# A change to a kernel

A Trainium2 kernel in Tile. Each change is traced through the code before it is run; then its result is given, and at the end why.

## The inputs

From the reference program:

~~~python
kernel_name = 'mk_sandwich_d1_jaxref_r4_96e569'
~~~

The reference program's inputs, by name, type and shape:

~~~text
L0_attn_hidden_states: float32 [16, 512, 512]
L0_attn_Wq: float32 [512, 512]
L0_attn_bq: float32 [512]
L0_attn_Wk: float32 [512, 512]
L0_attn_bk: float32 [512]
L0_attn_Wv: float32 [512, 512]
L0_attn_bv: float32 [512]
L0_attn_Wo: float32 [512, 512]
L0_attn_bo: float32 [512]
L0_ffn_gate_w: float32 [1408, 512]
L0_ffn_up_w: float32 [1408, 512]
L0_ffn_down_w: float32 [512, 1408]
L0_ffn_gate_s: float32 [1408]
L0_ffn_up_s: float32 [1408]
L0_ffn_down_s: float32 [512]
~~~

## The kernel

This version passes the check below.

~~~python
from collections import defaultdict
from contextlib import ExitStack
import concourse.bass as bass
import concourse.tile as tile
from concourse import mybir
from concourse.bass import ts
from concourse.masks import make_identity
from concourse._compat import with_exitstack
FP = mybir.dt.float32
FR = mybir.dt.float32r
AF = mybir.ActivationFunctionType
ALU = mybir.AluOpType
AX = mybir.AxisListType
EPS = 1e-5
BIG = 1e30
P = 128
T = 512
C = 512
DH = 16
H = C // DH
W = DH + 1
NB = T // P
NC = C // P
NG = H // 4
WIDTH = H * W + 32 - W + 1
STEPS = 6
MM = 1.0
TR = 0.15
M1 = 0.27
S_SETS = [[(3, 0, 512)], [(0, 384, 128), (2, 0, 384)], [(1, 0, 256)]]
S_DIAG = [(384, 512), (256, 512), (128, 256)]
ST_SETS = [[(0, 0, 512)], [(3, 0, 128), (1, 128, 384)], [(2, 0, 256)]]
class InOrder:
    def __init__(self, tc, engine):
        self.tc, self.engine = tc, engine
    def __getattr__(self, name):
        f = getattr(self.engine, name)
        def call(*args, **kwargs):
            return self.tc.keep_in_program_order(f(*args, **kwargs))
        return call
class Block:
    def __init__(self, tc, ctx, a):
        self.tc, self.a = tc, a
        nc = self.nc = tc.nc
        self.pe = InOrder(tc, nc.tensor)
        self.dve = InOrder(tc, nc.vector)
        self.act = InOrder(tc, nc.scalar)
        self.pool = InOrder(tc, nc.gpsimd)
        self.sp = InOrder(tc, nc.sync)
        self.B = a["x"].shape[0]
        self.F = a["wd"].shape[0]
        self.NF = self.F // P
        pool = lambda name, **k: ctx.enter_context(tc.tile_pool(name=name, **k))
        self.const = pool("const", bufs=1)
        self.work = pool("work", bufs=2)
        self.small = pool("small", bufs=5)
        self.dram = pool("dram", bufs=1, space=bass.MemoryType.DRAM)
        self.ps_s = pool("ps_s", bufs=1, space=bass.MemoryType.PSUM)
        self.ps_t = pool("ps_t", bufs=1, space=bass.MemoryType.PSUM)
        self.ps_av = pool("ps_av", bufs=1, space=bass.MemoryType.PSUM)
        self.ps_d = pool("ps_d", bufs=3, space=bass.MemoryType.PSUM)
        self.todo = defaultdict(list)
        self.step = 0
        self.exact = False
        for name in "xts xns xnts x1s x2ts ks qs mxs nms pts avs ots ocs rcs wts hts wfs yas xrs pieces".split():
            setattr(self, name, {})
        self.constants()
    def tile(self, shape, tag, bufs=None, pool=None, dtype=FP):
        kw = {} if bufs is None else {"bufs": bufs}
        return (pool or self.work).tile(shape, dtype, tag=tag, name=tag, **kw)
    def psum(self, name):
        return self.ps_d.tile([P, 512], FP, tag="d", name=name)
    def later(self, steps, f, *args):
        self.todo[self.step + steps].append((f, args))
    def constants(self):
        nc, a, con = self.nc, self.a, self.const
        for tb in range(NB):
            self.load_x(0, tb, ("x", "xr")[tb // 2], 2)
        ncol = sum(n for _, n in a["cols"][1])
        cols = con.tile([P, ncol], FP, tag="cols", name="cols")
        self.sp.dma_start(out=cols, in_=a["cols"][0])
        self.col, at = {}, 0
        for name, n in a["cols"][1]:
            self.col[name] = cols[:, at : at + n]
            at += n
        turn = con.tile([P, 2, T], FP, tag="turn", name="turn")
        self.cos, self.sin = turn[:, 0, :], turn[:, 1, :]
        nc.scalar.dma_start(out=turn, in_=a["turn"])
        for half in range(2):
            self.load_w(0, "q", half)
        for tb in range(NB):
            self.load_x(1, tb, "x1", 4)
        for half in range(2):
            self.load_w(0, "k", half)
        self.ident = con.tile([P, P], FP, tag="ident", name="ident")
        make_identity(nc, self.ident)
        self.neghalf = con.tile([P, 1], FP, tag="neghalf", name="neghalf")
        nc.gpsimd.memset(self.neghalf, -0.5)
        self.row = {}
        for name in ("bo", "dscale"):
            self.row[name] = con.tile([P, C], FP, tag=name, name=name)
            nc.scalar.dma_start(out=self.row[name], in_=a[name].partition_broadcast(P))
        self.gh = con.tile([P, self.NF], FP, tag="gh", name="gh")
        self.gu = con.tile([P, self.NF], FP, tag="gu", name="gu")
        self.mask = con.tile([P, 2 * P], FP, tag="mask", name="mask")
        nc.gpsimd.memset(self.mask, 0.0)
        for i in range(2):
            m = self.mask[:, ts(i, P)]
            nc.gpsimd.affine_select(
                out=m, in_=m, compare_op=ALU.is_ge, fill=-BIG, base=0, pattern=[[-1, P]], channel_multiplier=1
            )
        self.v17 = []
        for i in range(2):
            t = con.tile([P, NB, WIDTH], FP, tag=f"v17_{i}", name=f"v17_{i}")
            nc.gpsimd.memset(t, 0.0)
            nc.gpsimd.memset(t[:, :, DH : H * W : W], 1.0)
            self.v17.append(t)
        self.one = con.tile([P, P], FR, tag="one", name="one")
        nc.vector.memset(self.one.bitcast(FP), 1.0)
        self.qd, self.kd, self.od, self.rd = [], [], [], []
        for par in range(2):
            for c in range(NC):
                self.qd.append(self.dram.tile([P, 2, T], FP, tag=f"qd{par}{c}", name="qd"))
                self.kd.append(self.dram.tile([2, P, T], FP, tag=f"kd{par}{c}", name="kd"))
                self.od.append(self.dram.tile([8 * 32, T], FP, tag=f"od{par}{c}", name="od"))
                self.rd.append(self.dram.tile([8, T], FP, tag=f"rd{par}{c}", name="rd"))
        self.wgs = self.dram.tile([self.NF, P, 2, NC, P], FP, tag="wgs", name="wgs")
        self.wds = self.dram.tile([self.F, C], FP, tag="wds", name="wds")
        self.wd = con.tile([P, self.NF, C], FR, tag="wd", name="wd")
        self.xn1 = self.dram.tile([P, NC, T], FP, tag="xn1", name="xn1")
        self.odd = con.tile([P, 2 * self.NF], FP, tag="odd", name="odd")
        self.flag = con.tile([1, 1], mybir.dt.int32, tag="flag", name="flag")
        self.ones = con.tile([P, 1], FP, tag="ones", name="ones")
        nc.vector.memset(self.ones, 1.0)
    def load_checks(self):
        a, n = self.a, 2 * NC * P
        ht = self.tile([P, self.NF, T], "ht", bufs=1).rearrange("p f t -> p (f t)")
        xl = self.tile([P, NC, T], "xntfl", bufs=1).rearrange("p c t -> p (c t)")
        places = [ht[:, ts(i, n)] for i in range(self.NF * T // n)] + [xl[:, ts(i, n)] for i in range(NC * T // n)]
        small = [tag for tag, k in (("oc", 4), ("q2", 3), ("kh", 3), ("kl", 3)) for _ in range(k)]
        self.wgu0, self.wd0 = [], []
        def load(f):
            w = places.pop() if 3 <= f < self.NF - 1 else self.tile([P, n], "wf", bufs=3)
            self.sp.dma_start(out=w, in_=a["wgu"][f].rearrange("p w c j -> p (w c j)"))
            self.wgu0.append(w)
        for f in range(self.NF - 1):
            load(f)
        for f in range(self.NF):
            tag = small.pop()
            w = self.tile([P, C], tag, bufs=4 if tag == "oc" else 3)
            self.sp.dma_start(out=w, in_=a["wd"][ts(f, P), :])
            self.wd0.append(w)
        self.load_last = lambda: load(self.NF - 1)
    def check_weights(self):
        def check(i, w, r):
            self.act.copy(r, w)
            self.dve.scalar_tensor_tensor(w, w, 1.0, r, ALU.mult, ALU.not_equal, accum_out=self.odd[:, i : i + 1])
        def gate_up(f):
            if f == 1:
                self.load_last()
            w = self.wgu0[f]
            check(f, w, self.tile(list(w.shape), "pt", bufs=4, dtype=FR))
        def down(f):
            check(self.NF + f, self.wd0[f], self.wd[:, f, :])
        def total():
            n = self.small.tile([P, 1], FP, tag="ln_ve", name="odd_sum")
            self.dve.reduce_sum(out=n, in_=self.odd, axis=AX.X)
            p = self.psum("pm")
            self.pe.matmul(p[0:1, 0:1], n, self.ones, start=True, stop=True)
            self.dve.tensor_copy(self.flag, p[0:1, 0:1])
        return [lambda f=f, g=g: g(f) for g in (gate_up, down) for f in range(self.NF)] + [total]
    def load_x(self, b, tb, tag="x", bufs=2):
        t = self.tile([P, C], tag, bufs=bufs)
        self.sp.dma_start(out=t, in_=self.a["x"][b, ts(tb, P), :])
        self.xts[b, tb] = t
    def load_w(self, b, name, half):
        t = self.tile([P, NC, C // 2] if name in "qk" else [P, NC // 2, C], "w", bufs=4)
        self.sp.dma_start(out=t, in_=self.a["w" + name][half])
        self.wts[b, name, half] = t
    def load_xn1(self):
        t = self.xnts["a", 1] = self.tile([P, NC, T], "xnta", bufs=1)
        self.sp.dma_start(out=t, in_=self.xn1)
    def stats(self, src):
        st = self.small.tile([P, 6], FP, tag="ln_st", name="ln_st")
        mv = self.small.tile([P, 2], FP, tag="ln_mv", name="ln_mv")
        ve = self.small.tile([P, 1], FP, tag="ln_ve", name="ln_ve")
        rstd = self.small.tile([P, 1], FP, tag="ln_rstd", name="ln_rstd")
        shift = self.small.tile([P, 1], FP, tag="ln_sh", name="ln_sh")
        self.dve.bn_stats(out=st, in_=src)
        self.dve.bn_aggr(out=mv, in_=st)
        self.dve.tensor_scalar_add(ve, mv[:, 1:2], EPS)
        self.pool.tensor_tensor(rstd, ve, self.neghalf, ALU.pow)
        self.pool.tensor_scalar(shift, mv[:, 0:1], rstd, -1.0, ALU.mult, ALU.mult)
        return rstd, shift
    def scaled(self, out, src, mr):
        self.act.activation(out, src, AF.Identity, bias=mr[1], scale=mr[0])
    def turn(self, tiles, key, tb, to, big):
        st = {}
        def go(c):
            if c == 0:
                st["p"] = self.psum("px")
            self.pe.transpose(st["p"][:, ts(c, P)], tiles[key, tb][:, ts(c, P)], self.ident)
            if c == NC - 1:
                del tiles[key, tb]
                p = st["p"].rearrange("p (c t) -> p c t", c=NC)
                if big == "xntf" and self.exact:
                    if tb == 0:
                        to[key] = [self.tile([P, NC, T], big + i, bufs=1, dtype=FR) for i in ("", "l")]
                    hi, lo = (t[:, :, ts(tb, P)] for t in to[key])
                    self.act.copy(hi, p)
                    self.dve.tensor_tensor(lo, p, hi, ALU.subtract)
                    return
                if tb == 0:
                    to[key] = self.tile([P, self.NF if big == "ht" else NC, T], big, bufs=1)[:, 0:NC, :]
                self.act.copy(to[key][:, :, ts(tb, P)], p)
        return [(TR, lambda c=c: go(c)) for c in range(NC)]
    def product(self, name, n, lhs, rhs, tail, cost=MM):
        st = {}
        def go(i):
            if i == 0:
                st["p"] = self.psum(name)
            self.pe.matmul(st["p"], lhs(i), rhs(i), start=(i == 0), stop=(i == n - 1))
            if i == n - 1:
                tail(st["p"])
        return [(cost, lambda i=i: go(i)) for i in range(n)]
    def norm_1(self, b, tb):
        xt = self.xts.pop((b, tb))
        mr = self.stats(xt)
        def rest():
            xn = self.tile([P, C], "xn", bufs=2)
            self.scaled(xn, xt, mr)
            self.xns[("a", b), tb] = xn
            if tb + 2 < NB:
                self.load_x(b, tb + 2)
        return rest
    def v_block(self, b, tb):
        def tail(p):
            self.act.copy(
                self.v17[b % 2][:, tb, 0 : H * W].rearrange("p (h w) -> p h w", w=W)[:, :, 0:DH],
                p.rearrange("p (h d) -> p h d", d=DH),
            )
        return self.product("pv", NC, lambda c: self.xnts["a", b][:, c, ts(tb, P)], lambda c: self.wts[b, "v", c // 2][:, c % 2, :], tail)
    def fold_bias(self):
        bo = self.row["bo"]
        def tail(p):
            self.dve.tensor_tensor(bo, p, bo, ALU.add)
        return self.product(
            "po",
            NC,
            lambda c: self.col["bv"][:, c : c + 1].to_broadcast([P, P]),
            lambda c: self.wts[-1, "o", c // 2][:, c % 2, :],
            tail,
        )
    def qk_block(self, b, name, c):
        bias = self.col["b" + name]
        st = {}
        def tail(p):
            ya = st["a"] = self.tile([P, T], "ya", bufs=1)
            ys = st["s"] = self.tile([P, T], "ys", bufs=1)
            for h in range(2):
                i, o = slice(64 * h, 64 * h + 64), slice(64 - 64 * h, 128 - 64 * h)
                self.act.activation(ys[o, :], p[i, :], AF.Identity, bias=bias[i, c : c + 1])
            self.dve.scalar_tensor_tensor(ya, p, bias[:, c : c + 1], self.cos, ALU.add, ALU.mult)
            self.pool.tensor_tensor(ys, ys, self.sin, ALU.mult)
        def rest():
            ya, ys = st["a"], st["s"]
            self.dve.tensor_tensor(ya, ya, ys, ALU.add)
            hi, lo = st["y"] = [self.tile([P, T], n, bufs=2, dtype=FR) for n in ("yh", "yl")]
            self.act.copy(hi, ya)
            self.pool.tensor_tensor(lo, ya, hi, ALU.subtract)
        def store():
            i = (b % 2) * NC + c
            for part, y in enumerate(st["y"]):
                if name == "q":
                    d = self.qd[i][:, part, :].rearrange("(h r) t -> h r t", r=DH)
                else:
                    d = self.kd[i][part].rearrange("(h r) t -> h r t", r=DH)
                for h in range(2):
                    self.sp.dma_start(out=d[:, 8 * h : 8 * h + 8, :], in_=y[64 * h : 64 * h + 64, :].bitcast(FP))
        return self.product(
            "p" + name, NC, lambda i: self.wts[b, name, c // 2][:, i, ts(c % 2, P)], lambda i: self.xnts["a", b][:, i, :], tail
        ), rest, store
    def o_block(self, b, tb):
        st = {}
        def tail(p):
            x1 = st["x1"] = self.tile([P, C], "x1", bufs=4)
            self.dve.tensor_tensor(x1, p, self.row["bo"], ALU.add)
            st["mr"] = self.stats(x1)
        def rest_1():
            x1 = self.x1s[b, tb] = st["x1"]
            self.scaled(x1, x1, st["mr"])
            self.pool.tensor_tensor(x1, x1, self.xrs.pop((b, tb)), ALU.add)
            if tb + 2 < NB:
                self.load_xr(b, tb + 2)
        def rest_2():
            st["mr"] = self.stats(st["x1"])
        def rest_3():
            xn = self.tile([P, C], "xn", bufs=2)
            self.scaled(xn, st["x1"], st["mr"])
            self.xns[("f", b), tb] = xn
        return self.product(
            "po", NC, lambda c: self.ocs[b, c][:, ts(tb, P)], lambda c: self.wts[b, "o", c // 2][:, c % 2, :], tail
        ), rest_1, rest_2, rest_3
    def load_xr(self, b, tb):
        t = self.tile([P, C], "xr", bufs=2)
        self.sp.dma_start(out=t, in_=self.a["x"][b, ts(tb, P), :])
        self.xrs[b, tb] = t
    def load_wf(self, b, f):
        if self.exact:
            t = self.tile([P, 2, NC, P], "wf", bufs=3, dtype=FR)
            self.sp.dma_start(out=t.bitcast(FP), in_=self.wgs[f])
        else:
            t = self.tile([P, 2, NC, P], "wf", bufs=3)
            self.sp.dma_start(out=t, in_=self.a["wgu"][f])
        self.wfs[b, f] = t
    def gate_up(self, b, f):
        st = {}
        def tail_g(p):
            st["g"] = p
            sg = st["sg"] = self.tile([P, T], "sg", bufs=2)
            self.act.activation(sg, p, AF.Tanh, scale=self.gh[:, f : f + 1])
            self.dve.scalar_tensor_tensor(sg, sg, 1.0, p, ALU.add, ALU.mult)
        def tail_u(p):
            if f == 0:
                self.hts[b] = self.tile([P, self.NF, T], "ht", bufs=1)
            self.dve.scalar_tensor_tensor(self.hts[b][:, f, :], p, self.gu[:, f : f + 1], st["sg"], ALU.mult, ALU.mult)
        if self.exact:
            x = lambda i: self.xnts["f", b][i % 2][:, i // 2, :]
            w = lambda k: (lambda i: self.wfs[b, f][:, k, i // 2, :])
            g = self.product("pg", 2 * NC, w(0), x, tail_g, M1)
            return g + self.product("pu", 2 * NC, w(1), x, tail_u, M1)
        x = lambda c: self.xnts["f", b][:, c, :]
        g = self.product("pg", NC, lambda c: self.wfs[b, f][:, 0, c, :], x, tail_g)
        u = self.product("pu", NC, lambda c: self.wfs[b, f][:, 1, c, :], x, tail_u)
        return g + u
    def down(self, b, tb):
        st = {}
        def tail(p):
            y = st["y"] = self.tile([P, C], "y", bufs=2)
            self.dve.tensor_tensor(y, p, self.row["dscale"], ALU.mult)
            st["mr"] = self.stats(y)
        def rest():
            y = st["y"]
            self.scaled(y, y, st["mr"])
            self.pool.tensor_tensor(y, y, self.x1s.pop((b, tb)), ALU.add)
        def store():
            self.sp.dma_start(out=self.a["out"][b, ts(tb, P), :], in_=st["y"])
        if self.exact:
            return self.product(
                "pd",
                2 * self.NF,
                lambda i: self.pieces[b, tb, i // 8][i % 2][:, i // 2 % 4, :],
                lambda i: self.wd[:, i // 2, :],
                tail,
                M1,
            ), rest, store
        return self.product(
            "pd", self.NF, lambda f: self.hts[b][:, f, ts(tb, P)], lambda f: self.wd[:, f, :], tail
        ), rest, store
    def split(self, b, tb, k):
        n = min(4, self.NF - 4 * k)
        h = self.hts[b][:, 4 * k : 4 * k + n, ts(tb, P)]
        hi, lo = (self.tile([P, 4, P], i, bufs=2, dtype=FR) for i in ("hh", "hl"))
        self.act.copy(hi[:, 0:n, :], h)
        self.pool.tensor_tensor(lo[:, 0:n, :], h, hi[:, 0:n, :], ALU.subtract)
        self.pieces[b, tb, k] = hi, lo
    @staticmethod
    def merge(items, f, after, key=None):
        items.append(("after", after, f, key))
    @staticmethod
    def laid(items):
        out, waiting = [], []
        for item in items:
            if item[0] == "after":
                waiting.append([*item[1:]])
                continue
            if item[0] == "need":
                for w in [w for w in waiting if w[2] == item[1]]:
                    out.append((0, w[1]))
                    waiting.remove(w)
                continue
            out.append(item)
            for w in waiting:
                w[0] -= item[0]
            for w in [w for w in waiting if w[0] <= 0]:
                out.append((0, w[1]))
                waiting.remove(w)
        return out + [(0, w[1]) for w in waiting]
    def dense(self, b):
        L = []
        nxt, old = b + 1 < self.B, b >= 1
        o, bn = b - 1, b + 1
        do = lambda f, *args: L.append((0, lambda: f(*args)))
        def qk(name, c):
            items, rest, store = self.qk_block(bn, name, c)
            L.extend(items)
            self.merge(L, rest, 3)
            self.merge(L, store, 5.5)
        if nxt:
            for tb in range(NB):
                L += self.v_block(bn, tb)
            for c in range(NC):
                if c < 2:
                    do(self.load_w, o, "o", c)
                qk("q", c)
                if c % 2:
                    do(self.load_w, bn, "k", c // 2)
        elif b < self.B:
            L.append((28 * MM, lambda: None))
        if not nxt:
            for half in range(2):
                do(self.load_w, o, "o", half)
        later = []
        if old:
            do(self.load_xr, o, 0)
            do(self.load_xr, o, 1)
            for tb in range(NB):
                items, *rests = self.o_block(o, tb)
                L += items
                for r, k in zip(rests, (3.5, 6.5, 9.5)):
                    if r is rests[2] and tb >= 2:
                        later.append(r)
                    else:
                        self.merge(L, r, k, ("f", tb))
        for c in range(NC):
            if old:
                if c < 2:
                    do(self.load_wf, o, c)
                L.append(("need", ("f", c)))
                L += self.turn(self.xns, ("f", o), c, self.xnts, "xntf")
                if c < 2:
                    self.merge(L, later[c], 5, ("f", c + 2))
            if nxt:
                qk("k", c)
        return L
    def load_group(self, n):
        b, g = divmod(n, NG)
        i, rows = (b % 2) * NC + g // 2, slice(64 * (g % 2), 64 * (g % 2) + 64)
        q = self.tile([P, T], "q2", bufs=3, dtype=FR)
        self.sp.dma_start(out=q.bitcast(FP), in_=self.qd[i][rows, :, :].rearrange("r i t -> (r i) t"))
        ks = []
        for part, tag in enumerate(("kh", "kl")):
            t = self.tile([P, T], tag, bufs=3, dtype=FR)
            k = self.kd[i][part, rows, :].unsqueeze(1).to_broadcast([64, 2, T])
            self.sp.dma_start(out=t.bitcast(FP), in_=k)
            ks.append(t)
        self.qs[n], self.ks[n] = q, ks
    def scores(self, n, m, i):
        third, pair = divmod(i, 2)
        ps = pm = None
        todo = []
        if 0 <= n < self.B * NG:
            ps = self.ps_t.tile([P, 2, T], FP, tag="st", name="st")
            q, ks, mx = self.qs[n], self.ks[n], self.mxs[n]
            for jj in range(2):
                j = 32 * (2 * pair + jj)
                r, r2 = slice(j, j + 32), slice(j, j + 2)
                todo.append([])
                for kb, at, w in ST_SETS[third]:
                    out, x = ps[:, jj, at : at + w], q[r, T - w : T]
                    todo[-1] += [
                        (out, ks[0][r, ts(kb, P)], x, True, False),
                        (out, ks[1][r, ts(kb, P)], x, False, False),
                        (out, self.one[r2, :], mx[r2, T - w : T], False, True),
                    ]
        if 0 <= m < self.B * NG:
            if n < 0 and i % 2:
                pm = self.ps_t.tile([P, 2, T], FP, tag="st", name="st")
            else:
                pm = self.ps_s.tile([P, 2, T], FP, tag="s", name="s")
            q, ks = self.qs[m], self.ks[m]
            for jj in range(2):
                j = 32 * (2 * (1 - pair) + jj)
                r = slice(j, j + 32)
                todo.append([])
                for qb, at, w in S_SETS[third]:
                    out, x = pm[:, jj, at : at + w], q[r, ts(qb, P)]
                    todo[-1] += [(out, x, ks[0][r, 0:w], True, False), (out, x, ks[1][r, 0:w], False, True)]
        for i in range(max((len(t) for t in todo), default=0)):
            for t in todo:
                if i < len(t):
                    out, l, r, first, last = t[i]
                    self.pe.matmul(out, l, r, start=first, stop=last)
        if ps is not None:
            self.weights(n, third, pair, ps)
        if pm is not None:
            self.maxima(m, third, 1 - pair, pm)
    def maxima(self, m, third, pair, s):
        if m not in self.nms:
            self.nms[m] = self.tile([P, 4, NB], "nm", bufs=2)
        nm = self.nms[m]
        blocks = S_SETS[third]
        first, last = S_DIAG[third]
        diag = s[:, :, first:last]
        mask = self.mask[:, 0 : last - first].unsqueeze(1).to_broadcast([P, 2, last - first])
        self.dve.tensor_tensor(diag, diag, mask, ALU.add)
        for qb, at, w in blocks:
            self.dve.tensor_reduce(
                out=nm[:, 2 * pair : 2 * pair + 2, qb], in_=s[:, :, at : at + w], axis=AX.X, op=ALU.max, negate=True
            )
    def turn_maxima(self, m):
        p = self.psum("pm")
        self.pe.transpose(p[0:16, 0:P], self.nms.pop(m).rearrange("p j b -> p (j b)"), self.ident)
        hi, lo = [self.tile([16, P], i, bufs=1, dtype=FR) for i in ("nmh", "nml")]
        self.act.copy(hi, p[0:16, 0:P])
        self.dve.tensor_tensor(lo, p[0:16, 0:P], hi, ALU.subtract)
        mx = self.mxs[m] = self.tile([P, T], "mx", bufs=2, dtype=FR)
        def put():
            for i, t in enumerate((hi, lo)):
                self.sp.dma_start(out=mx[i:P:32, :].bitcast(FP), in_=t.bitcast(FP))
        self.later(1, put)
    def weights(self, n, third, pair, ps):
        pt = self.tile([P, 2, T], "pt", bufs=4)
        w = sum(w for _, _, w in ST_SETS[third])
        self.act.activation(pt[:, :, :w], ps[:, :, :w], AF.Exp, scale=0.25)
        if len(ST_SETS[third]) == 2:
            d = pt[:, :, 0 : 2 * P]
            pat = [[0, 2], [0, 2], [1, P]]
        else:
            d = pt[:, :, 0:P]
            pat = [[0, 2], [1, P]]
        self.pool.affine_select(out=d, in_=d, compare_op=ALU.is_ge, fill=0.0, base=0, pattern=pat, channel_multiplier=-1)
        self.pts[n, third, pair] = pt
    def values(self, n, third):
        b, g = divmod(n, NG)
        if third == 0:
            self.avs[n] = self.ps_av.tile([P, T], FP, tag="av", name="av")
        av = self.avs[n]
        for kb, at, w in ST_SETS[third]:
            for j in range(4):
                h = 4 * g + j
                self.pe.matmul(
                    av[32 * j : 32 * j + 32, T - w : T],
                    self.v17[b % 2][:, kb, h * W : h * W + 32],
                    self.pts[n, third, j // 2][:, j % 2, at : at + w],
                    start=(kb == 0),
                    stop=(third == 2),
                )
        for pair in range(2):
            del self.pts[n, third, pair]
        if third == 2:
            del self.ks[n], self.qs[n], self.mxs[n]
            ot = self.tile([P, T], "ot", bufs=1)
            self.act.copy(ot, self.avs.pop(n))
            i = (b % 2) * NC + g // 2
            self.later(1, lambda: self.sp.dma_start(out=self.od[i][P * (g % 2) : P * (g % 2) + P, :], in_=ot))
            if g % 2:
                self.later(2, self.sums, b, g // 2)
    def sums(self, b, c):
        i = (b % 2) * NC + c
        od = self.od[i].rearrange("(h w) t -> h w t", w=32)
        s = self.tile([P, 32], "sum", bufs=2)
        self.sp.dma_start(out=s, in_=od[:, DH, :].rearrange("h (u t) -> h u t", t=32))
        oc = self.ocs[b, c] = self.tile([P, T], "oc", bufs=4)
        self.sp.dma_start(out=oc, in_=od[:, 0:DH, :])
        self.later(1, self.sums_2, b, c, s)
    def sums_2(self, b, c, s):
        i = (b % 2) * NC + c
        self.dve.reciprocal(s, s)
        self.sp.dma_start(out=self.rd[i].rearrange("h (u t) -> h u t", t=32), in_=s)
        rc = self.tile([P, T], "xr", bufs=2)
        self.sp.dma_start(out=rc, in_=self.rd[i].unsqueeze(1).to_broadcast([8, DH, T]))
        self.later(2, lambda: self.pool.tensor_tensor(self.ocs[b, c], self.ocs[b, c], rc, ALU.mult))
    def run_list(self, L, steps):
        L = self.laid(L)
        total = sum(c for c, _ in L)
        done, i = 0.0, 0
        for s in range(steps):
            goal = total * (s + 1) / steps
            while i < len(L) and (done + L[i][0] / 2 < goal or s == steps - 1):
                L[i][1]()
                done += L[i][0]
                i += 1
            yield
    def ffn_list(self, o, nxt2):
        L = []
        do = lambda f, *args: L.append((0, lambda: f(*args)))
        NK = (self.NF + 3) // 4
        for f in range(self.NF if o is not None else 0):
            if f + 2 < self.NF:
                do(self.load_wf, o, f + 2)
            L += self.gate_up(o, f)
            if self.exact and (f % 4 == 3 or f == self.NF - 1):
                do(self.split, o, 0, f // 4)
            if nxt2 is not None:
                if 3 <= f < 7:
                    do(self.load_w, nxt2, "vq"[(f - 3) // 2], (f - 3) % 2)
                elif 7 <= f < 9:
                    do(self.load_x, nxt2, f - 7)
        if o is None:
            for tb in range(2):
                do(self.load_x, nxt2, tb)
            for k in range(4):
                do(self.load_w, nxt2, "vq"[k // 2], k % 2)
        for tb in range(NB):
            if nxt2 is not None:
                st = {}
                def first(tb=tb, st=st):
                    st["rest"] = self.norm_1(nxt2, tb)
                do(first)
                self.merge(L, lambda st=st: st["rest"](), 4, ("a", tb))
            if o is not None:
                items, rest, store = self.down(o, tb)
                if self.exact and tb + 1 < NB:
                    for k in range(NK):
                        L += items[8 * k : 8 * k + 8]
                        do(self.split, o, tb + 1, k)
                else:
                    L += items
                self.merge(L, rest, 4)
                self.merge(L, store, 8)
            if nxt2 is not None:
                L.append(("need", ("a", tb)))
                L += self.turn(self.xns, ("a", nxt2), tb, self.xnts, "xnta")
        return L
    def one_step(self, work, n, i):
        for f, args in self.todo.pop(self.step, []):
            f(*args)
        third, pair = divmod(i, 2)
        if i == 0 and n + 2 < self.B * NG:
            self.load_group(n + 2)
        self.scores(n, n + 2 if third >= 1 else n + 1, i)
        if i == 2 and 0 <= n + 1 < self.B * NG:
            self.turn_maxima(n + 1)
        for t, at in ((0, 3), (1, 5), (2, 7)):
            k, j = divmod(at, STEPS)
            if j == i and 0 <= n - k < self.B * NG:
                self.values(n - k, t)
        next(work, None)
        self.step += 1
    def front(self):
        nc = self.nc
        self.load_checks()
        checks = self.check_weights()
        def check(n):
            for _ in range(min(n, len(checks) - 1)):
                checks.pop(0)()
        def norm(b, tb):
            xt = self.xts.pop((b, tb))
            mr = self.stats(xt)
            def rest():
                xn = self.xns[("a", b), tb] = self.tile([P, C], "xn", bufs=2)
                if b == 0:
                    self.dve.tensor_scalar(xn, xt, mr[0], mr[1], ALU.mult, ALU.add)
                else:
                    self.scaled(xn, xt, mr)
            return rest
        def turn(b, tb):
            for _, f in self.turn(self.xns, ("a", b), tb, self.xnts, ("xnta", "xntf")[b]):
                f()
        rest = None
        for tb in range(NB):
            now = norm(0, tb)
            if tb:
                rest()
                turn(0, tb - 1)
            rest = now
        rest()
        turn(0, NB - 1)
        r = [norm(1, 0), norm(1, 1)]
        check(1)
        for f in r:
            f()
        rests = []
        for name in "qk":
            for c in range(NC):
                items, rest, store = self.qk_block(0, name, c)
                for _, f in items[:2]:
                    f()
                for f in rests:
                    f()
                for _, f in items[2:]:
                    f()
                rests = [rest, store]
                if name == "q":
                    if c < 2:
                        turn(1, c)
                        r = norm(1, c + 2)
                        check(1)
                        r()
                    else:
                        turn(1, c)
                check(2)
            if name == "q":
                for half in range(2):
                    self.load_w(0, "v", half)
            else:
                self.sp.dma_start(out=self.xn1, in_=self.xnts["a", 1])
        for f in rests:
            f()
        check(len(checks))
        nc.vector.tensor_scalar_mul(self.gh, self.col["gs"], 0.5)
        nc.vector.tensor_tensor(self.gu, self.gh, self.col["us"], ALU.mult)
        for tb in range(NB):
            for _, f in self.v_block(0, tb):
                f()
            if tb == 2:
                checks.pop(0)()
        self.wts[1, "v", 0], self.wts[1, "v", 1] = self.wts[0, "v", 0], self.wts[0, "v", 1]
        for tb in range(2):
            for _, f in self.v_block(1, tb):
                f()
    def first_list(self):
        L = []
        do = lambda f, *args: L.append((0, lambda: f(*args)))
        do(self.load_xn1)
        for half in range(2):
            do(self.load_w, 1, "v", half)
        for tb in range(2, NB):
            L += self.v_block(1, tb)
        for half in range(2):
            do(self.load_w, 1, "q", half)
        for tb in range(2):
            do(self.load_x, 2, tb)
        def qk(name, c):
            items, rest, store = self.qk_block(1, name, c)
            L.extend(items)
            self.merge(L, rest, 3)
            self.merge(L, store, 5.5)
        for c in range(NC):
            if c < 2:
                do(self.load_w, -1, "o", c)
            qk("q", c)
            if c % 2:
                do(self.load_w, 1, "k", c // 2)
        for c in range(NC):
            st = {}
            def first(c=c, st=st):
                st["rest"] = self.norm_1(2, c)
            do(first)
            self.merge(L, lambda st=st: st["rest"](), 2, ("a", c))
            qk("k", c)
            L.append(("need", ("a", c)))
            L += self.turn(self.xns, ("a", 2), c, self.xnts, "ht")
        L += self.fold_bias()
        for k in range(4):
            do(self.load_w, 2, "vq"[k // 2], k % 2)
        if self.exact:
            for f in range(self.NF):
                L.insert(16 + 6 * f, (0, lambda f=f: self.sp.dma_start(out=self.wgs[f], in_=self.a["wgu"][f])))
        return L
    def run(self):
        self.front()
        odd = self.nc.values_load(self.flag, min_val=0, max_val=1 << 22)
        kept = {k: v.copy() for k, v in vars(self).items() if isinstance(v, dict)}
        with self.tc.If(odd == 0) as arm:
            self.exact = True
            self.batches()
            self.flush()
        vars(self).update(kept)
        with arm.Else():
            self.exact = False
            self.step = 0
            self.sp.dma_start(out=self.wds, in_=self.a["wd"])
            self.wd = self.wd.bitcast(FP)
            self.sp.dma_start(out=self.wd, in_=self.wds.rearrange("(f p) c -> p f c", p=P))
            self.batches()
    def flush(self):
        for k in sorted(self.todo):
            for f, args in self.todo.pop(k):
                f(*args)
    def batches(self):
        B = self.B
        work = self.run_list(self.first_list(), 56)
        self.load_group(0)
        for n, i0 in ((-2, 2), (-1, 0)):
            for i in range(i0, STEPS):
                self.one_step(work, n, i)
        for b in range(B):
            if b:
                L = self.dense(b) + self.ffn_list(b - 1, b + 2 if b + 2 < B else None)
                work = self.run_list(L, NG * STEPS)
            for g in range(NG):
                for i in range(STEPS):
                    self.one_step(work, b * NG + g, i)
        for i in range(STEPS + 2):
            self.one_step(iter(()), B * NG + i // STEPS, i % STEPS)
        for _, f in self.laid(self.dense(B) + self.ffn_list(B - 1, None)):
            f()
@with_exitstack
def kernel_body(ctx, tc, **a):
    Block(tc, ctx, a).run()
def rope_table(np):
    frame, gamma = 144, 0.5
    theta = np.float32(10000.0) ** (-np.arange(0, DH, 2, dtype=np.float32) / np.float32(DH))
    place = np.arange(T)
    temporal = np.floor((place // frame) * gamma)
    angle = sum((p.astype(np.float32)[:, None] * theta).astype(np.float64) for p in (place, temporal))
    cos = np.tile(np.cos(angle).T, (16, 1))
    sin = np.tile(np.sin(angle).T, (8, 1))
    return cos.astype(np.float32), np.concatenate([-sin, sin]).astype(np.float32)
def kernel(**inputs):
    import numpy as np
    import concourse.bacc as bacc
    from concourse.bass_utils import run_bass_kernel_spmd
    a = {k: np.asarray(v) for k, v in inputs.items()}
    x = a["L0_attn_hidden_states"]
    ins, cols = {"x": x}, {}
    order = np.arange(C).reshape(NC, 8, 2, DH // 2).transpose(0, 2, 1, 3).reshape(-1)
    for w in "qkvo":
        m, v = a[f"L0_attn_W{w}"].T, a[f"L0_attn_b{w}"]
        if w in "qk":
            ins[f"w{w}"] = m[:, order].reshape(NC, P, 2, C // 2).transpose(2, 1, 0, 3)
        else:
            ins[f"w{w}"] = m.reshape(2, NC // 2, P, C).transpose(0, 2, 1, 3)
        if w == "o":
            ins["bo"] = v
        else:
            cols[f"b{w}"] = (v[order] if w in "qk" else v).reshape(NC, P).T
    g, u = (a[f"L0_ffn_{n}_w"].reshape(-1, P, NC, P).transpose(0, 3, 2, 1) for n in ("gate", "up"))
    ins["wgu"] = np.stack([g, u], 2)
    ins["wd"] = a["L0_ffn_down_w"].T
    cols["gs"] = a["L0_ffn_gate_s"].reshape(-1, P).T
    cols["us"] = a["L0_ffn_up_s"].reshape(-1, P).T
    ins["cols"] = np.concatenate(list(cols.values()), 1)
    ins["dscale"] = a["L0_ffn_down_s"]
    ins["turn"] = np.stack(rope_table(np), 1)
    nc = bacc.Bacc("TRN2", target_bir_lowering=False, num_devices=1, dynamic_dma_scratch_size=1024)
    arrays, args = {}, {}
    for name, v in ins.items():
        v = np.ascontiguousarray(v)
        arrays[f"in_{name}"] = v
        args[name] = nc.dram_tensor(f"in_{name}", v.shape, mybir.dt.from_np(v.dtype), kind="ExternalInput").ap()
    args["cols"] = args["cols"], [(name, v.shape[1]) for name, v in cols.items()]
    out = nc.dram_tensor("out_0", x.shape, FP, kind="ExternalOutput").ap()
    with tile.TileContext(nc) as tc:
        kernel_body(tc, **args, out=out)
    r = run_bass_kernel_spmd(nc, [arrays], core_ids=[0])
    return r.results[0]["out_0"]
~~~

## The check

Each version is built for the chip and then run in the instruction-level simulator with its race detector on. The run must end, and the outputs must be finite and agree with the reference within bounds. A version can fail by a data race, a semaphore race, a deadlock, NaN or inf, wrong values, a read of memory that it has not written, or a refusal by the build. The simulator fills memory that was never written with NaN and refuses most reads of bytes that still belong to an earlier tile. Tile gives a tile its slot at its first write; tiles of one tag take their slots in the order in which the code first writes them, while other ready work may be reordered; a deadlock over slots is found when the kernel is built.

## Change 1, to the kernel above

~~~diff
--- before.py
+++ after.py
@@ -62,6 +62,7 @@
         self.todo = defaultdict(list)
         self.step = 0
         self.exact = False
+        self.spare = [(self.B - 2, 2), (self.B - 2, 3), (self.B - 1, 3)]
         for name in "xts xns xnts x1s x2ts ks qs mxs nms pts avs ots ocs rcs wts hts wfs yas xrs pieces".split():
             setattr(self, name, {})
         self.constants()
@@ -283,7 +284,8 @@
     def o_block(self, b, tb):
         st = {}
         def tail(p):
-            x1 = st["x1"] = self.tile([P, C], "x1", bufs=4)
+            tag, bufs = ("x", 2) if (b, tb) in self.spare else ("x1", 4)
+            x1 = st["x1"] = self.tile([P, C], tag, bufs=bufs)
             self.dve.tensor_tensor(x1, p, self.row["bo"], ALU.add)
             st["mr"] = self.stats(x1)
         def rest_1():
@@ -386,7 +388,7 @@
                 out.append((0, w[1]))
                 waiting.remove(w)
         return out + [(0, w[1]) for w in waiting]
-    def dense(self, b):
+    def dense(self, b, between=()):
         L = []
         nxt, old = b + 1 < self.B, b >= 1
         o, bn = b - 1, b + 1
@@ -405,9 +407,7 @@
                 qk("q", c)
                 if c % 2:
                     do(self.load_w, bn, "k", c // 2)
-        elif b < self.B:
-            L.append((28 * MM, lambda: None))
-        if not nxt:
+        else:
             for half in range(2):
                 do(self.load_w, o, "o", half)
         later = []
@@ -418,17 +418,18 @@
                 items, *rests = self.o_block(o, tb)
                 L += items
                 for r, k in zip(rests, (3.5, 6.5, 9.5)):
-                    if r is rests[2] and tb >= 2:
+                    if r is rests[2] and tb >= 2 and nxt:
                         later.append(r)
                     else:
                         self.merge(L, r, k, ("f", tb))
+        L += between
         for c in range(NC):
             if old:
                 if c < 2:
                     do(self.load_wf, o, c)
                 L.append(("need", ("f", c)))
                 L += self.turn(self.xns, ("f", o), c, self.xnts, "xntf")
-                if c < 2:
+                if c < len(later):
                     self.merge(L, later[c], 5, ("f", c + 2))
             if nxt:
                 qk("k", c)
@@ -545,7 +546,7 @@
             i = (b % 2) * NC + g // 2
             self.later(1, lambda: self.sp.dma_start(out=self.od[i][P * (g % 2) : P * (g % 2) + P, :], in_=ot))
             if g % 2:
-                self.later(2, self.sums, b, g // 2)
+                self.later(8 if b == self.B - 2 and g < NG - 1 else 2, self.sums, b, g // 2)
     def sums(self, b, c):
         i = (b % 2) * NC + c
         od = self.od[i].rearrange("(h w) t -> h w t", w=32)
@@ -572,11 +573,10 @@
                 done += L[i][0]
                 i += 1
             yield
-    def ffn_list(self, o, nxt2):
+    def gate_ups(self, o, nxt2):
         L = []
         do = lambda f, *args: L.append((0, lambda: f(*args)))
-        NK = (self.NF + 3) // 4
-        for f in range(self.NF if o is not None else 0):
+        for f in range(self.NF):
             if f + 2 < self.NF:
                 do(self.load_wf, o, f + 2)
             L += self.gate_up(o, f)
@@ -587,32 +587,55 @@
                     do(self.load_w, nxt2, "vq"[(f - 3) // 2], (f - 3) % 2)
                 elif 7 <= f < 9:
                     do(self.load_x, nxt2, f - 7)
-        if o is None:
-            for tb in range(2):
-                do(self.load_x, nxt2, tb)
-            for k in range(4):
-                do(self.load_w, nxt2, "vq"[k // 2], k % 2)
-        for tb in range(NB):
+        return L
+    def downs(self, o, nxt2, tbs=range(NB)):
+        L = []
+        do = lambda f, *args: L.append((0, lambda: f(*args)))
+        NK = (self.NF + 3) // 4
+        for tb in tbs:
             if nxt2 is not None:
                 st = {}
                 def first(tb=tb, st=st):
                     st["rest"] = self.norm_1(nxt2, tb)
                 do(first)
                 self.merge(L, lambda st=st: st["rest"](), 4, ("a", tb))
-            if o is not None:
-                items, rest, store = self.down(o, tb)
-                if self.exact and tb + 1 < NB:
-                    for k in range(NK):
-                        L += items[8 * k : 8 * k + 8]
-                        do(self.split, o, tb + 1, k)
-                else:
-                    L += items
-                self.merge(L, rest, 4)
-                self.merge(L, store, 8)
+            items, rest, store = self.down(o, tb)
+            if self.exact and tb + 1 < NB:
+                for k in range(NK):
+                    L += items[8 * k : 8 * k + 8]
+                    do(self.split, o, tb + 1, k)
+            else:
+                L += items
+            self.merge(L, rest, 4)
+            self.merge(L, store, 8)
             if nxt2 is not None:
                 L.append(("need", ("a", tb)))
                 L += self.turn(self.xns, ("a", nxt2), tb, self.xnts, "xnta")
         return L
+    def last_list(self):
+        L = []
+        do = lambda f, *args: L.append((0, lambda: f(*args)))
+        o = self.B - 1
+        for tb in range(2):
+            do(self.load_xr, o, tb)
+        blocks = [self.o_block(o, tb) for tb in range(NB)]
+        n = NC - 1
+        def rests(tb):
+            for r, k in zip(blocks[tb][1:], (2.5, 5, 7.5)):
+                self.merge(L, r, k, ("f", tb))
+        for tb in range(2):
+            L += blocks[tb][0][:n]
+        L += self.downs(o - 1, None, (2,))
+        for tb in range(NB):
+            L += blocks[tb][0][n if tb < 2 else 0 :]
+            rests(tb)
+        for f in range(2):
+            do(self.load_wf, o, f)
+        L += self.downs(o - 1, None, (3,))
+        for tb in range(NB):
+            L.append(("need", ("f", tb)))
+            L += self.turn(self.xns, ("f", o), tb, self.xnts, "xntf")
+        return L + self.gate_ups(o, None) + self.downs(o, None)
     def one_step(self, work, n, i):
         for f, args in self.todo.pop(self.step, []):
             f(*args)
@@ -768,14 +791,23 @@
                 self.one_step(work, n, i)
         for b in range(B):
             if b:
-                L = self.dense(b) + self.ffn_list(b - 1, b + 2 if b + 2 < B else None)
+                if b < B - 1:
+                    L = self.dense(b)
+                    L += self.gate_ups(b - 1, b + 2 if b + 2 < B else None)
+                    if b < B - 2:
+                        L += self.downs(b - 1, b + 2)
+                else:
+                    L = self.downs(b - 2, None, (0, 1)) + self.dense(b, self.downs(b - 2, None, (2, 3)))
+                    L += self.gate_ups(b - 1, None)
                 work = self.run_list(L, NG * STEPS)
             for g in range(NG):
                 for i in range(STEPS):
                     self.one_step(work, b * NG + g, i)
+        L = [(0, lambda half=half: self.load_w(B - 1, "o", half)) for half in range(2)]
+        work = self.run_list(L + self.downs(B - 2, None, (0, 1)), STEPS + 2)
         for i in range(STEPS + 2):
-            self.one_step(iter(()), B * NG + i // STEPS, i % STEPS)
-        for _, f in self.laid(self.dense(B) + self.ffn_list(B - 1, None)):
+            self.one_step(work, B * NG + i // STEPS, i % STEPS)
+        for _, f in self.laid(self.last_list()):
             f()
 @with_exitstack
 def kernel_body(ctx, tc, **a):
~~~

### Trace

1. Hunks in order.
- `self.spare` names three (batch, block) pairs.
- `o_block` takes x1 for those from tag "x" (bufs 2) instead of "x1" (bufs 4).
- `dense` gains `between`, loses the 28-unit filler, and merges all rests when there is no next batch.
- `values` delays `sums` from 2 to 8 steps for batch B-2, except its last group.
- `ffn_list` becomes `gate_ups` and `downs(o, nxt2, tbs)`; tags "hh"/"hl" (bufs 2), "ht" (1), "y" and PSUM tag "d" are touched.
- `last_list` is new and orders the tail.
- `batches` moves the downs of batch B-3 into round B-1 and those of blocks 0 and 1 of B-2 into the closing steps.

2. Sizes. `7 <= f < 9` must issue both `load_x` calls, so NF is at least 9. `load_checks` needs NF-4 places out of NF/2+2, so NF is at most 12. Hence `NK = (self.NF + 3) // 4` is 3 in every case. NF = 11 and B = 4 are used below; `first_list` works on batch 2, so B is at least 3. `NG` is 8, so a round has 48 steps.

3. Tag "x". Could the parked x1 tiles meet live loads? The last `load_x` calls serve batch 3, normalised in round 1. Blocks (2,2) and (2,3) then take both slots in round 3 and hold them until their `down` rests. Block (3,3) needs the slot of (2,2). In `last_list`, `downs(o - 1, None, (2,))` comes first, and its rest (after 4 units) falls inside block 2's items, before block 3's tail at 10 units. That merge closes it.

4. Tag "x1". Round 2 fills four slots with (1,0) to (1,3). In round 3, (2,0) needs (1,0), whose rest lands 4 units into down(1,1), which lasts 22*0.27 = 5.94. Block (2,1) needs (1,1), whose rest comes after the four items of o_block(2,0), ahead of (2,1)'s tail. In the tail, (3,0) and (3,1) reuse (1,2) and (1,3), and (3,2) reuses (2,0). The slots suffice.

5. Tag "ht", bufs 1. `hts[1]` is written in round 2 and last read by the splits and downs of batch 1 in round 3. `gate_up(2, 0)`, which writes the next "ht", follows `between` in the list. The order fits.

6. Round 2 to round 3 in the exact arm. `gate_ups(1, None)` ends with `split(1,0,2)`. `hi, lo = (self.tile([P, 4, P], i, bufs=2, dtype=FR) for i in ("hh", "hl"))` has two slots, so this third piece needs the slot of piece (1,0,0), which is read by items 0 to 7 of down(1,0), hi by the even ones. Does ACT stall too long? Round 3's cost is 23.76 (downs) + 16 (o blocks) + 2.4 (turns) + 47.52 (gate/up) = 89.68, or 1.868 a step. Step 0 issues items 0 to 6, so hi is free once item 6 runs. Before those items PE needs only step 0's scores, whose "st" slot is released by an exp issued before the split. ACT resumes. `lo` on Pool waits for item 7 in step 1; no PE work before it needs a later Pool instruction, because `values` reads weights at least two steps old. This bridge holds.

7. Splits inside `downs(1, None, (0, 1))`. For tb = 0, `split(1,1,0)` follows item 7 and needs piece (1,0,1), read by items 8 to 15. `split(1,1,1)` needs (1,0,2), read by items 16 to 21. `split(1,1,2)` needs (1,1,0), read by items 0 to 7 of down(1,1), which follows at once. A split reached before the step's goal leaves at most one step boundary before the seventh following item, because a step carries 6.919 items. One boundary is harmless, as in step 6.

8. For tb = 1 the same branch runs: `if self.exact and tb + 1 < NB:` with `do(self.split, o, tb + 1, k)` for k = 0, 1, 2. Pieces (1,2,0) and (1,2,1) take both slots; (1,2,2) needs the slot of (1,2,0). Who reads (1,2,0)? Only items 0 to 7 of down(1,2). Where are they now? The list is `self.downs(b - 2, None, (0, 1)) + self.dense(b, self.downs(b - 2, None, (2, 3)))`, and `L += between` stands after all four `o_block`s. Previously down(o,2) followed down(o,1) directly.

9. Timing by hand. `split(1,2,2)` is reached at cost 11.88, in step 6 (goal 13.08). The 16 units of o blocks run to 27.88, about step 14. So down(1,2) is issued some eight steps after the split.

10. Engine order across that gap. `self.act.copy(hi[:, 0:n, :], h)` is hi's first write and goes through `InOrder`, which calls `keep_in_program_order`. ACT stops there until items 0, 2, 4 and 6 of down(1,2) have run on PE. Step 7's exp, `self.act.activation(pt[:, :, :w], ps[:, :, :w], AF.Exp, scale=0.25)`, stands behind that copy. Step 7's scores can still be written, since step 6's exp was ahead of the split. Step 8's scores need a new "st" tile from `ps_t`, which has `bufs=1`, and its slot is freed only by step 7's exp. PE, also kept in order, stops at step 8's scores, ahead of down(1,2).

11. Could something break the circle? The hh slot waits for PE's down(1,2); PE waits for the st slot; that slot waits for ACT; ACT waits for the hh slot. A different simulated duration does not alter any of these edges. The body of `keep_in_program_order` is not printed; its name and the wrappers on each engine say that an exp cannot pass the copy. Pool's `lo` subtract stalls behind the same pieces, so it offers no way round.

12. Does the failure depend on input data? The exact arm sits in `tc.If(odd == 0)`, and its instructions are generated whichever branch is taken. The slots for both arms are assigned at build. The non-exact arm makes no pieces and does not have the cycle.

13. Remaining places. The closing `downs(B - 2, None, (0, 1))` also leaves `split(2,2,2)` pending, but only six PSUM-only o_block matmuls stand before down(2,2), using two of the three "d" slots, so PE reaches it. In `last_list`, down(2,2) emits the splits for tb 3 while o_block tails and rests intervene; PE needs only DVE tails for its PSUM there, so that looks passable. The delay of `sums` to 8 steps stays within the round before its consumer, the o blocks of batch 2 in round 3.

14. Weighing. Slots of "x", "x1" and "ht" close. The certain fault is the third hh/hl piece of block 2 of batch B-3, requested before the o blocks while its slot's readers come after them: a cycle among ACT, PE and the one-slot `ps_t`. Forecast: a deadlock over slots, found at build.

Verdict before the run: it deadlocks (chance of passing: 7 in 100).

### Result

The version deadlocked.

~~~text
DeadlockException: Deadlock detected!
Tile hh_33490 (needed by I-33492, InstTensorCopy from kernel.py::39) is waiting for a slot of tag 'hh' (without tag= or offset=, a tile's tag is its name) of pool 'work' (bufs=2); all of that tag's slots are held by hh_33405, hh_33444.
Tile st_33531 (needed by I-33533, InstMatmult from kernel.py::39) is waiting for a slot of tag 'st' (without tag= or offset=, a tile's tag is its name) of pool 'ps_t' (bufs=1); all of that tag's slots are held by st_33504.
If the tiles on a line above must be live at the same time, raise bufs= for their tag or give some of them another tag.
  line 858, in kernel: with tile.TileContext(nc) as tc:
~~~

## Trying a fix

Step 10 found it: hh_33490 is the third piece of a block whose readers follow the o blocks, and st_33531 waits behind the stalled exp. A repair can request it beside its readers. Likewise `rests[2]` asks for a third "xn" (bufs=2) before `between` ends, ahead of the turns.

~~~diff
--- before.py
+++ after.py
@@ -419,5 +419,5 @@
                 L += items
                 for r, k in zip(rests, (3.5, 6.5, 9.5)):
-                    if r is rests[2] and tb >= 2 and nxt:
+                    if r is rests[2] and tb >= 2:
                         later.append(r)
                     else:
@@ -601,8 +601,11 @@
                 self.merge(L, lambda st=st: st["rest"](), 4, ("a", tb))
             items, rest, store = self.down(o, tb)
+            if self.exact and tb and tb == tbs[0]:
+                do(self.split, o, tb, NK - 1)
             if self.exact and tb + 1 < NB:
                 for k in range(NK):
                     L += items[8 * k : 8 * k + 8]
-                    do(self.split, o, tb + 1, k)
+                    if k < NK - 1 or tb + 1 in tbs:
+                        do(self.split, o, tb + 1, k)
             else:
                 L += items
~~~

Two pieces now cross each gap, and the third is requested directly before the items that free its slot. This also covers both gaps of `last_list`. The third and fourth "xn" follow the turns that free slots; at most four statistics then wait in five slots. The risk left is another tag, such as "xr" or "oc", whose slots meet the moved lists; hand counts put their releases before their requests, so a pass is likely. Chance of passing: 80 in 100.

The patched version passed the check.

The pass confirms that the split hunk cures the fault for the check; the patched version was not run on a chip. The "xn" hunk was not run alone, so its need is unproven; it gives up merging `rests[2]` early in the last `dense`. The forecast's "The third and fourth "xn" follow the turns that free slots" is false for `last_list`: `rests(2)` still requests the third before the turns, and in the non-exact arm `rests(3)` requests the fourth there too. That did not stop the build: no scores stand in `last_list`, so by hand PE reaches the turns while ACT waits for a slot.

## Why change 1 failed

The rule that decides the case is the two-slot limit of "hh" and "hl" together with program order on each engine. It comes from the code and the message: where, as with `InOrder` here, an engine's work is kept in program order, a blocked slot request holds the later work of its engine, so its slot's readers must not depend on that work. Before the change, down of block 2 followed block 1 directly, so those readers came at once. For "xn" the same rule is a hand count; no run isolates it.

On a chip. The build stops while the instructions are being ordered, so no program exists and nothing reaches a chip.

The trace in hindsight. Steps 8 to 10 decided it, and they hold. The cost of 11.88, the split in step 6 and the stop at step 8's scores recount correctly.

Step 10 rested on the unprinted body of `keep_in_program_order`; the message bears out the order assumed. NF = 11 follows from the printed inputs; B = 4 does not, as they give 16.

The trace did not count "xn", whose third tile the last `dense` requested during `between`, ahead of the turns that free its slots. The pass does not show whether that alone would have stopped the build.

The patched version moves the pending splits of step 13 beside their readers, so its run does not test that step's reading. By hand the reading holds: the tails of down(2,2) and of o blocks (3,0) to (3,2) do not wait for the stalled ACT and free their "d" slots. The tail of (3,3) does wait for it, but two slots are enough for (3,3) and down(2,3), so PE reaches the items that free the pieces.

To carry over. When work is inserted between the items that request tiles of a tag and the items that read them, count the tiles outstanding across the gap against `bufs`, for every tag whose requests and readers the gap separates. If they exceed it, follow what is queued behind the blocked write on its engine to see whether the readers depend on it.
